# A change to a kernel

A Trainium2 kernel in Tile. Each change is traced through the code before it is run; then its result is given, and at the end why.

## The inputs

From the reference program:

~~~python
kernel_name = 'mk_cond_seq_d2_seqx_r2_6e005e'
~~~

The reference program's inputs, by name, type and shape:

~~~text
x: float32 [2, 2048, 512]
cond_1024: float32 [2, 512]
mask_BxSxSx11_ik0: int32 [2, 2048, 2048, 11]
L0_cond_Wq: float32 [512, 512]
L0_cond_bq: float32 [512]
L0_cond_Wk: float32 [512, 512]
L0_cond_bk: float32 [512]
L0_cond_Wv: float32 [512, 512]
L0_cond_bv: float32 [512]
L0_cond_Wo: float32 [512, 512]
L0_cond_bo: float32 [512]
L0_cond_Wln1: float32 [512, 1024]
L0_cond_bln1: float32 [1024]
L0_cond_Wln2: float32 [512, 1024]
L0_cond_bln2: float32 [1024]
L0_cond_W1: float32 [512, 2048]
L0_cond_b1: float32 [2048]
L0_cond_W2: float32 [2048, 512]
L0_cond_b2: float32 [512]
L1_cond_W_self: float32 [512, 1024]
L1_cond_b_self: float32 [512]
L1_cond_w_bias: float32 [11]
L1_cond_b_bias: float32 []
L1_cond_Wq: float32 [2, 512, 512]
L1_cond_bq: float32 [2, 512]
L1_cond_Wk: float32 [2, 512, 512]
L1_cond_bk: float32 [2, 512]
L1_cond_Wout: float32 [2, 16, 32, 512]
L1_cond_bout: float32 [2, 512]
~~~

## The kernel

This version passes the check below. Parts that the changes do not touch are left out, as marked.

~~~python
import math
from collections import deque
from contextlib import ExitStack, contextmanager
import concourse.bass as bass
import concourse.tile as tile
from concourse import mybir
from concourse.bass import ds, ts
from concourse.masks import make_identity
from concourse._compat import with_exitstack
F32 = mybir.dt.float32
F32R = mybir.dt.float32r
F16 = mybir.dt.float16
BF16 = mybir.dt.bfloat16
I32 = mybir.dt.int32
AF = mybir.ActivationFunctionType
ALU = mybir.AluOpType
AX = mybir.AxisListType
PSUM = bass.MemoryType.PSUM
DRAM = bass.MemoryType.DRAM
P = 128
B, S, D = 2, 2048, 512
KC = D // P
H, HD = 16, 32
NG = H // 4
FF = 2048
NFC = FF // P
NT = S // P
# ... lines 28 to 34 stand in the diff
NR = 4 * M
HC = 6
GR = 36
# ... lines 38 to 54 stand in the diff
    p1, f1 = p0 + 1, f0 + 1
    for s, c in ap.ap:
        if s and s % size == 0:
            p1 += (c - 1) * (s // size)
        else:
            f1 += (c - 1) * s
    f0, f1 = f0 * width, f1 * width
    if t.space == PSUM:
# ... lines 63 to 71 stand in the diff
        self.before = last.all if last is not None else ()
class Order:
    LATENCY = {"PE": dict(PE=0, ACT=230, DVE=290, POOL=270, SP=100),
               "ACT": dict(PE=280, ACT=150, DVE=155, POOL=180, SP=100),
# ... lines 76 to 81 left out
        self.data = 0.0
# ... lines 83 to 85 left out
    def add(self, engine, call, name, args, kw):
# ... lines 87 to 100 left out
        c, op.after = cost(engine, name, outs[0], ins, kw)
        op.cost += c
        op.kind = kind(engine, name, args, ins)
        def wait(other, read=False):
            if other is op:
                return
            if other.engine == engine and not other.after:
                late = self.LATENCY[engine][engine] if read else 0
            else:
                late = self.LATENCY[other.engine][engine] + other.after
            deps[other] = max(deps.get(other, 0), other.cost + late)
        for a, write in [(a, False) for a in ins] + [(a, True) for a in outs]:
# ... lines 113 to 117 left out
            for other in met:
                wait(other, not write)
            if write:
                for box, other in use.reads:
                    if meet(box, r):
                        wait(other)
# ... lines 124 to 128 left out
            if not met:
                for other in use.before:
                    wait(other)
# ... lines 132 to 138 left out
        op.engine, op.calls, op.cost, op.deps, op.start = engine, [], 0, {}, None
# ... lines 140 to 143 left out
    def flush(self):
# ... lines 145 to 147 left out
        def ready(op):
            t = max((d.start + late + (d.wait if late else 0) for d, late in op.deps.items()),
# ... lines 150 to 162 left out
        while len(done) < len(self.ops):
# ... lines 164 to 174 left out
            if op.kind is not None and op.kind != self.kind[e]:
                op.start += SWITCH[e]
                self.kind[e] = op.kind
# ... lines 178 to 186 stand in the diff
                if n.left == 0:
                    ready(n)
        done.sort(key=lambda op: (op.start, op.index))
# ... lines 190 to 196 stand in the diff
AHEAD = 100.0
LAUNCH, DONE = 1000.0, 1800.0
BANK = 2048
SWITCH = {"PE": 40.0, "ACT": 1283.0}
def kind(engine, name, args, ins):
    if engine == "PE":
# ... lines 203 to 214 stand in the diff
    if engine == "PE":
        wide = ins[0].dtype == F32
        return n * 0.4167 * (1 if not wide else 2 if name == "transpose" else 4) + 1, 0.0
    if engine == "ACT":
# ... lines 219 to 222 left out
    fast = name in ("tensor_copy", "tensor_scalar", "memset") and not psum
# ... lines 224 to 226 left out
        self.order, self.name, self.engine = order, name, engine
# ... lines 228 to 232 left out
class Slots:
    def __init__(self, order, pool, plan):
        self.order, self.pool, self.plan, self.turn = order, pool, plan, {}
    def __call__(self, tag, shape, dtype, name):
        ring = self.plan.get(tag, [tag])
        i = self.turn[tag] = self.turn.get(tag, -1) + 1
        slot = ring[i % len(ring)]
        t = self.pool.tile(shape, dtype, name=name, tag=slot)
        self.order.home[t.tensor.name] = slot
        return t
# ... lines 243 to 268 stand in the diff
        "kbd": ["l4", "l5", "l6", "l7"], "kv": ["l8"], "kh": ["m1_0", "m1_1"],
        "x2t": ["vf0", "vf1", "ab0", "ab1"], "oos": ["l0", "l1", "l2", "l3"], "sc": ["v0", "v1", "v2"],
        "rwr": ["v3"], "gar": ["h2"], "gmx": ["mv_0", "mv_1"], "gsm": ["tr_0", "tr_1"], "o": el[2:4],
# ... lines 272 to 278 left out
):
    nc = tc.nc
    const = ctx.enter_context(tc.tile_pool(name="const", bufs=1))
    dram = ctx.enter_context(tc.tile_pool(name="dram", bufs=1, space=DRAM))
    sb_pool = ctx.enter_context(tc.tile_pool(name="slots", bufs=1))
# ... lines 284 to 287 left out
    T, V, A, G, Q = (Engine(order, n, e) for n, e in (
        ("PE", nc.tensor), ("DVE", nc.vector), ("ACT", nc.scalar), ("POOL", nc.gpsimd),
        ("SP", nc.sync)))
    sb = Slots(order, sb_pool, places())
    bank = Slots(order, ps_pool, {"st": ["st0", "st1"], "ph": ["mx0", "mx1", "av"],
                                  "pg": ["mx0", "mx1", "av"]})
    def fixed(shape, name, dtype=F32):
        return const.tile(shape, dtype, name=name, tag=name)
    def load(t, src):
        Q.dma_start(out=t, in_=src)
        return t
    def copy(eng, dst, src):
        if eng is A:
            A.copy(dst, src)
        elif eng is G:
            G.tensor_scalar(dst, src, 1.0, 0.0, ALU.mult, ALU.add)
        else:
            V.tensor_copy(dst, src)
    def split(hi, lo, src, eh, el):
        copy(eh, hi, src)
        el.tensor_tensor(lo, src, hi.bitcast(F32), ALU.subtract)
    def mm3(acc, lh, ll, rh, rl, start, stop):
        T.matmul(acc, lhsT=lh, rhs=rh, start=start, stop=False)
        T.matmul(acc, lhsT=lh, rhs=rl, start=False, stop=False)
        T.matmul(acc, lhsT=ll, rhs=rh, start=False, stop=stop)
    kpf = lambda w: w.rearrange("(k p) f -> p k f", p=P)
    eps = fixed([P, 1], "eps")
    G.memset(eps, EPS)
    mods = fixed([P, 2, 2 * KC, B], "mods")
    qb_c = fixed([P, B, KC, 2], "qb_c")
    gsum = fixed([P, B * NT], "gsum")
# ... lines 319 to 333 stand in the diff
        return [load(sb(tag, [P, 2, D], F32, f"x_{b}_{tb}_{i}"),
                     x[b, tb * TB + i * TB // 2:tb * TB + (i + 1) * TB // 2, :]
                     .rearrange("(t p) f -> p t f", p=P)) for i in range(2)]
    order.on = True
    cond_t = load(fixed([P, KC, B], "cond_t"), condT)
    bln = [load(fixed([P, 2 * KC], f"bln{i}"), bc) for i, bc in enumerate((bln1C, bln2C))]
# ... lines 340 to 350 stand in the diff
            T.matmul(pm[:, 0:B], lhsT=w(k), rhs=cond_t[:, k, :], start=(k == 0),
                     stop=(k == KC - 1))
        yield
        V.tensor_scalar(mods[:, i, oc, :], pm[:, 0:B], bln[i][:, oc:oc + 1],
# ... lines 355 to 358 left out
    def up():
        i = n_up[0] = n_up[0] + 1
        i %= 6
        return halves[i // 2][:, i % 2, :] if i < 4 else \
            bank("av" if i == 4 else "misc", [P, TB], F32, f"up_{n_up[0]}")
    def misc():
        n_up[0] += 1
        return bank("misc", [P, TB], F32, f"misc_{n_up[0]}")
# ... lines 367 to 380 stand in the diff
        for i in range(n):
            st = sb("bn", [P, 6], F32, f"st_{name}_{i}")
            V.bn_stats(st, src(i))
            V.bn_aggr(mv[:, i, :], st)
# ... lines 385 to 389 left out
    def norm_block(ps, xt, ln, b, name, hi, lo, tag, stats=None, lows=(V, G)):
# ... lines 391 to 400 left out
        for c in range(KC):
            pt = ps()
            for t in range(4):
                T.transpose(pt[:, ts(t, P)], xt[t // 2][:, t % 2, ts(c, P)], ident)
            hf = sb(tag, [P, TB], F32, f"hf_{name}_{c}")
            A.activation(hf, pt, AF.Identity, bias=mods[:, ln, KC + c, b:b + 1],
# ... lines 407 to 420 stand in the diff
                side.popleft()()
        def product(operands):
            pp = ps()
# ... lines 424 to 431 left out
        def finish_q(g, pp, dst):
            o2 = sb("qk2", [P, 2, TB], F32R, f"q2_{b}_{tb}_{g}")
            A.activation(o2[:, 0, :], pp, AF.Identity, bias=bq_c[:, g:g + 1])
            V.scalar_tensor_tensor(o2[:, 1, :], pp, bq_c[:, g:g + 1],
                                   o2[:, 0, :].bitcast(F32), ALU.add, ALU.subtract)
            Q.dma_start(out=dst, in_=o2.bitcast(F32))
        def finish_k(g, pp, dst):
# ... lines 439 to 500 stand in the diff
            finish_v(t, vf)
            yield
        while side:
# ... lines 504 to 515 stand in the diff
                Q.dma_start(out=kst[i][j][3 * HD:KS, a].bitcast(F32), in_=ones)
    hl_p = [fixed([P, 32], f"hl_{i}", F32R) for i in range(2)]
    for i in range(2):
        G.memset(hl_p[i].bitcast(F32), 0.0)
# ... lines 520 to 525 stand in the diff
            Q.dma_start(out=dst[v * HD:(v + 1) * HD], in_=src[part])
    def load_queries(n, j):
        b, h = heads[n]
        put(qst[n % 2][j].bitcast(F32).rearrange("p a t -> p (a t)"),
# ... lines 530 to 546 stand in the diff
        return (0, *first[m]) if m < NU else (m // NU, m % NU // 2, m % 2)
    def pair_scores(m, c):
# ... lines 549 to 558 stand in the diff
        if n not in m2s:
            m2s[n] = sb("m2", [P, NT, 2], F32, f"m2_{n}")
        sums = sb("sums", [P, TB], BF16, f"sums_{m}")
        V.tensor_tensor_reduce(out=sums, in0=mxs.pop((m, 0)), in1=mxs.pop(m), scale=1.0,
                               scalar=-3.4e38, op0=ALU.add, op1=ALU.max,
                               accum_out=m2s[n][:, t, half:half + 1])
# ... lines 565 to 571 stand in the diff
        tr = sb("tr", [P, 32], F32, f"tr_{n}_{j}")
        V.transpose(tr, hl.bitcast(F32))
        rd = row_dram[n % 2 * 2 + j]
        Q.dma_start(out=rd, in_=tr)
        Q.dma_start(out=qst[n % 2][j].bitcast(F32)[3 * HD:KS].rearrange("v i t -> v (i t)")
                    .rearrange("v (j a c) -> v j a c", a=4, c=32),
                    in_=rd.rearrange("(a v j) c -> v j a c", a=4, v=4)[0:2])
    def scores(u):
        n, qb, kp = u // NU, u % NU // 8, u % 8
# ... lines 581 to 604 stand in the diff
    def weigh(u):
        n, qb, kp = u // NU, u % NU // 8, u % 8
        b, h = heads[n]
        g, hh = h // 4, h % 4
        eh, el = es.pop(u)
        if kp == 0:
            avs[0] = bank("av", [P, 4, VC], F32, f"av_{n}_{qb}")
        av = avs[0]
# ... lines 613 to 631 stand in the diff
        Q.dma_start(
            out=o_dram[b][g][ts(qb, TB), ts(hh, HD)].rearrange("(t p) f -> p t f", p=P), in_=o)
# ... lines 634 to 646 stand in the diff
    class Background:
        def __init__(self, steps, pace):
            self.steps, self.pace, self.due, self.n = steps, pace, 0.0, 0
        def step(self):
# ... lines 651 to 658 left out
    def attend(n, work=None):
        for u in range(n * NU, (n + 1) * NU):
# ... lines 661 to 664 left out
            if m < N:
                magnitude(m)
                pair_scores(m, 0)
                if u < NT // 2:
                    largest(m)
                    first_largest(NT + 2 * u)
                    first_largest(NT + 2 * u + 1)
                elif u == NT // 2:
                    largest_rows(0, 1)
                if m + 1 < N:
# ... lines 675 to 686 stand in the diff
            if work is not None:
                order.gate = gates.get(u - 2)
                work.step()
                order.gate = None
    wo = {}
    def output_weights():
# ... lines 693 to 698 stand in the diff
        ng = len(groups)
        def loaded(t):
            i, r = b * NTB + t // 4, ts(t % 4, P)
            ob = sb("ob" + tail, [P, ng, P], F32, f"ob_{b}_{groups[0]}_{t}")
# ... lines 703 to 741 left out
        for fc in range(KC):
# ... lines 743 to 759 left out
    h2 = {}
    def second_norm(ps, i, xtag, tag):
# ... lines 762 to 765 left out
        hi, lo = h2[i] = [], []
# ... lines 767 to 771 left out
    h1 = {}
    first = [(t, a) for t0 in (0, NT // 2) for a in range(2) for t in range(t0, t0 + NT // 2)]
    def first_largest(m):
        pair_scores(m, 1)
# ... lines 776 to 812 stand in the diff
    largest_rows(0, 0)
    scores(0)
# ... lines 815 to 821 stand in the diff
            yield
            for i in range(4):
                st = sb("bn", [P, 6], F32, f"st_b_{tb}_{i}")
                V.bn_stats(st, xt[i // 2][:, i % 2, :])
# ... lines 826 to 829 left out
        for tb in range(NTB):
# ... lines 831 to 835 left out
    work = Background(second_batch(), PACES[0])
    for n in range(half - 2):
        attend(n, work)
    work.rest()
    for n in range(half - 2, half):
        attend(n)
# ... lines 842 to 848 stand in the diff
    for n in range(half, 2 * half - 4):
        attend(n, work)
    work.rest()
# ... lines 852 to 861 stand in the diff
        n_up[0] += 1
        return bank("ph", [P, TB], F32, f"ph_{n_up[0]}")
    pairs = [bank("st", [P, 2, TB], F32, f"pairs_{i}") for i in range(2)]
    po = [pairs[i // 2][:, i % 2, :] for i in range(4)]
    def weight(shape, name):
        return sb("w", shape, F32R, name)
    w1h, w1l, w2h, w2l = [], [], [], []
# ... lines 869 to 878 stand in the diff
                        (w1h[j][:, k2, :], w1l[j][:, k2, :], kpf(W1)[:, k2, ts(j, 2 * P)]),
                        (w2h[j][:, a:a + 1, :], w2l[j][:, a:a + 1, :],
                         W2[ts(2 * j + a, P), :].rearrange("(o p) f -> p o f", o=1))):
                    r = load(sb("wr", list(h_.shape), F32, f"wr_{n}"), src)
# ... lines 883 to 927 left out
    RC = HC * M
    chunks = [(j, min(HC, H - j)) for j in range(0, H, HC)]
    NCH = len(chunks)
# ... lines 931 to 936 left out
    def folded():
# ... lines 938 to 944 left out
        def spill(dst, shape, src, eh, el):
            n_f[0] += 1
            both = sb("fs", [shape[0], 2, *shape[1:]], F32R, f"fs_{n_f[0]}")
            for v in range(2):
                t = both[:, v]
                if v == 0:
                    hi = t
# ... lines 952 to 981 left out
        for fc in range(KC):
# ... lines 983 to 994 left out
        for d in range(2):
# ... lines 996 to 1010 left out
            for b in range(B):
# ... lines 1012 to 1046 left out
                vf = sb("fv", [RC, D], F32, f"vof_{b}_{d}")
# ... lines 1048 to 1075 left out
    b2_b = load(sb("b2", [P, D], F32, "b2_b"), b2.partition_broadcast(P))
# ... lines 1077 to 1083 left out
    for i in range(B * NTB):
        hi, lo = h2.pop(i)
        nxt = second_norm(misc, i + 1, "x1", "hf_m") if i + 1 < B * NTB else None
        held = None
        gs = {}
        def mlp_out(fc):
            g2 = gs.pop(fc)
# ... lines 1091 to 1094 left out
            rt = load(sb("res", [P, D], F32, f"res_{i}_{t}"), x1_dram[i][ts(t, P), :])
            G.tensor_tensor(rt, rt, b2_b, ALU.add)
            return rt
        for fc in range(NFC):
# ... lines 1099 to 1105 left out
            if fc == NFC - 1 and nxt is not None:
                for _ in nxt:
                    pass
            if fc >= 2:
                mlp_out(fc - 2)
            gf = sb("gf", [P, TB], F32, f"gf_{i}_{fc}")
# ... lines 1112 to 1118 stand in the diff
            if i == 0:
                for _ in range(7):
                    next(out_work, None)
# ... lines 1122 to 1129 left out
        res = [residual(t) for t in range(4)]
# ... lines 1131 to 1136 left out
        for j, work in ((0, out_work), (NTB, lab_work), (B * NTB - 2, fold_work),
                        (B * NTB - 1, graph_work)):
# ... lines 1139 to 1165 left out
    rows = sb("w", [4, B, D], F32, "rows")
    for b in range(B):
        Q.dma_start(out=rows[0:1, b, :], in_=cond_dram[b:b + 1])
# ... lines 1169 to 1176 stand in the diff
        oo = sb("oos", [P, 2, 2, M], F32, f"oo2_{i}")
        Q.dma_start(out=oo.rearrange("p o d m -> p (o d m)"), in_=lab_dram[i])
        ga = gars[:, i % 4]
# ... lines 1180 to 1229 left out
        T.matmul(pp, lhsT=ga, rhs=rwr[:, b, :], start=False, stop=False)
# ... lines 1231 to 1238 left out
        Q.dma_start(out=out[b, ts(t, P), :], in_=o)
# ... lines 1240 to 1292 left out
~~~

## The check

Each version is built for the chip and then run in the instruction-level simulator with its race detector on. The run must end, and the outputs must be finite and agree with the reference within bounds. A version can fail by a data race, a semaphore race, a deadlock, NaN or inf, wrong values, a read of memory that it has not written, or a refusal by the build. The simulator fills memory that was never written with NaN and refuses most reads of bytes that still belong to an earlier tile. Tile gives a tile its slot at its first write; tiles of one tag take their slots in the order in which the code first writes them, while other ready work may be reordered; a deadlock over slots is found when the kernel is built.

## Change 1, to the kernel above

~~~diff
--- before.py
+++ after.py
@@ -28,7 +28,7 @@
 TB = 512
 NTB = S // TB
 NU = NTB * NT // 2
-VC = 1 + 3 * HD
+VC = 1 + 2 * HD
 M = 20
 L = 11
 HM = H * M
@@ -38,17 +38,26 @@
 SCALE = 1.0 / math.sqrt(HD)
 TOP = 14 * math.log(2.0) / SCALE
 EPS = 1e-5
-SHARES = (208, 736), (160, 768), (224, 960)
-PACES = 0.9, 0.33, 0.55
+SHARES = 656, 656, 656
+LOW, WEIGH = 6, 8
+PACES = 1.35, 0.33, 0.55
 NEG = 9000000000000000.0
 class Op:
     __slots__ = ("index", "engine", "calls", "kind", "cost", "after", "deps", "left", "next",
                  "start", "wait")
 def region(ap, home):
     t = ap.tensor
-    span = sum((c - 1) * s for s, c in ap.ap) + 1
     if isinstance(t, bass.DRamTensorHandle) or t.space == DRAM:
-        return t.name, (0, 1, ap.offset, ap.offset + span)
+        box, at = [], ap.offset
+        for k in range(len(t.shape)):
+            step = math.prod(t.shape[k + 1:])
+            i, at = divmod(at, step)
+            ext = sum((c - 1) * (s // step) for s, c in ap.ap
+                      if s and s >= step and (k == 0 or s < step * t.shape[k]))
+            box += [i, i + 1 + ext]
+            if i + ext >= t.shape[k]:
+                return t.name, tuple(v for n in t.shape for v in (0, n))
+        return t.name, tuple(box)
     size = math.prod(t.shape[1:])
     width = mybir.dt.size(ap.dtype)
     p0, f0 = divmod(ap.offset, size)
@@ -63,9 +72,9 @@
         return home[t.name], (0, P, f0 // BANK * BANK, -(-f1 // BANK) * BANK)
     return home.get(t.name, t.name), (p0, p1, f0, f1)
 def meet(a, b):
-    return a[0] < b[1] and b[0] < a[1] and a[2] < b[3] and b[2] < a[3]
+    return all(a[i] < b[i + 1] and b[i] < a[i + 1] for i in range(0, len(a), 2))
 def covers(a, b):
-    return a[0] <= b[0] and b[1] <= a[1] and a[2] <= b[2] and b[3] <= a[3]
+    return all(a[i] <= b[i] and b[i + 1] <= a[i + 1] for i in range(0, len(a), 2))
 class Use:
     def __init__(self, tile, last):
         self.tile, self.writes, self.reads, self.all = tile, [], [], set()
@@ -178,9 +187,10 @@
             self.free[e] = op.start + op.cost
             op.wait = 0
             if op.after:
-                begin = op.start + LAUNCH
+                late = 0.0 if e == "SP" else 690.0
+                begin = op.start + LAUNCH + late
                 op.wait = max(0.0, self.data - begin)
-                self.data = max(self.data, begin) + op.after - DONE
+                self.data = max(self.data, begin) + op.after - DONE - late
             done.append(op)
             for n in op.next:
                 n.left -= 1
@@ -190,7 +200,7 @@
         for op in done:
             for call, args, kw in op.calls:
                 ins = call(*args, **kw)
-                if op.after == 0:
+                if op.after == 0 or op.engine != "SP":
                     self.tc.keep_in_program_order(ins)
             op.calls = op.next = op.deps = None
         self.ops = []
@@ -203,12 +213,15 @@
         return ins[0].dtype in (F16, BF16)
     if engine == "ACT" and name == "activation":
         f = args[2]
-        return None if f in (AF.Identity, AF.Abs) else f
+        return None if f in (AF.Identity, AF.Relu, AF.Square) else f
     return None
 def cost(engine, name, out, ins, kw):
     n = math.prod(c for _, c in out.ap[1:])
     if name == "dma_start":
-        return 470.0, DONE + math.prod(c for _, c in out.ap) * mybir.dt.size(out.dtype) / 180
+        size = mybir.dt.size(out.dtype)
+        rate = 360 if out.ap[-1][1] * size >= 512 else 180
+        after = math.prod(c for _, c in out.ap) * size / rate
+        return (470.0, DONE + after) if engine == "SP" else (1040.0, DONE + 690.0 + after)
     pointers = sum(math.prod(c for _, c in a.ap[1:]) == 1 for a in ins) if n > 1 else 0
     n_in = max([n] + [math.prod(c for _, c in a.ap[1:]) for a in ins])
     psum = any(getattr(a.tensor, "space", None) == PSUM for a in ins)
@@ -243,26 +256,29 @@
 def places():
     w = lambda *ranges: [f"w{i}" for a, b in ranges for i in range(a, b)]
     h = lambda *ranges: [f"h{i}" for a, b in ranges for i in range(a, b)]
-    eh, el = [f"eh{i}" for i in range(5)], [f"el{i}" for i in range(4)]
+    eh, el = [f"eh{i}" for i in range(3)], [f"el{i}" for i in range(4)]
+    d = [f"d{i}" for i in range(4)]
     plan = {
-        "raw": w((0, 4), (17, 23)), "wqk": w((7, 9), (11, 13), (0, 4)), "wv": [f"v{i}" for i in range(4)],
-        "x_a": w((30, 32), (28, 30)), "vs_a": w((23, 24), (4, 5)), "hf_a": ["hf", "ab0"],
-        "kf_a": ["h8", "el3"], "hh0": h((0, 4)), "hl0": h((4, 8)), "hh1": eh[0:4],
-        "hl1": eh[4:5] + el[0:3],
-        "e": w((0, 5)), "va": w((17, 23)), "va_rest": ["l4", "l5"], "eh": eh, "el": el,
-        "ab": ["ab0", "ab1"], "sums": ["l0"], "os": ["l1", "l2"],
-        "vs": w((23, 24)), "bias": w((24, 25)), "qk2": w((25, 27)), "u2": w((27, 28)),
-        "wg": w((28, 30)), "x": w((30, 32)), "kf": ["h8"], "uf": ["h9"], "vf": ["vf0", "vf1"],
+        "raw": d, "raw_v": w((17, 19)), "wv": [f"v{i}" for i in range(4)], "wg_a": w((28, 30)),
+        "wg_b": w((17, 21)), "x_a": w((30, 32), (15, 17)), "vs_a": w((23, 25)),
+        "hf_a": ["hf", "ab0"], "kf_a": ["h8", "el3"], "hh0": h((0, 4)), "hl0": h((4, 8)),
+        "hp1": eh[0:3], "hl1": el[0:2], "ones": ["el2"],
+        "squares": ["l0"], "g_c": ["l1"], "g_b": ["l2"], "w2": ["vf0", "hf"], "bnd": ["h9"],
+        "mag": ["el3"], "part": ["w10"],
+        "e": d, "va": w((17, 21)), "va_rest": ["l2", "l3"], "eh": eh + w((24, 25)), "el": el,
+        "ab": ["ab0", "ab1"], "sums": ["l0"], "os": ["l4", "l5"],
+        "vs": w((23, 24)), "bv": ["vf1"], "bo": w((29, 30)), "qk2": w((25, 27)), "u2": ["h9"],
+        "wg": w((28, 30)), "x": w((30, 32)), "kf": ["h8"], "uf": ["l1"], "vf": ["vf0"],
         "m2": ["m2_0", "m2_1"], "m1": ["m1_0", "m1_1"], "tr": ["tr_0", "tr_1"],
         "rec": ["rec_0", "rec_1"], "mv": ["mv_0", "mv_1"], "rstd": ["rstd_0", "rstd_1"],
         "bn": ["bn_0", "bn_1"],
         "wo": [f"v{i}" for i in range(4)], "xr": ["vf0", "vf1"], "ob": ["h8", "h9"],
         "oo2": w((25, 27)), "x1_a": w((30, 32)), "ob_b": ["l9"], "oo2_b": ["v2"],
-        "w": w((23, 24), (27, 32), (17, 20), (13, 17), (5, 7), (9, 11), (24, 27), (7, 9),
-               (11, 13), (20, 23), (0, 5)),
-        "gh": h((0, 4), (8, 9)), "gl": h((4, 8), (9, 10)), "x1": ["v0", "v1"], "hf_m": ["hf", "v3"],
-        "wr": ["ab0", "ab1"] + el[2:4], "gf": eh[0:2], "g2h": eh[2:4], "g2l": el[0:2], "b2": eh[4:5],
-        "res": el[2:4] + ["ab0", "ab1"],
+        "w": w((23, 24), (28, 29), (30, 32), (17, 19), (13, 17), (5, 7), (9, 11), (25, 27),
+               (29, 30), (7, 9), (11, 13), (19, 21), (24, 25)),
+        "dw": d, "gh": h((0, 4), (8, 9)), "gl": h((4, 8), (9, 10)), "x1": ["v0", "v1"],
+        "hf_m": ["hf", "v3"], "wr": ["ab0", "ab1"] + el[2:4], "gf": el[0:2], "g2": eh[0:2],
+        "b2": eh[2:3], "res": el[2:4] + ["ab0", "ab1"],
         "wbl": ["l0"], "ai": ["l1", "vf0", "vf1"], "af": ["l2"], "cv": ["l3"], "lab1": ["l4", "l5", "l6", "l7"],
         "cvt": ["l8"], "oo": ["l9"],
         "fw": ["vf0", "vf1"], "fv": ["ab0", "ab1"], "fs": ["v2"], "mm": ["l0", "l1", "l2", "l3"],
@@ -319,15 +335,17 @@
     x40 = fixed([P, KC, B, M], "x40")
     qk_dram = [[dram.tile([2, D, S], F32, name=f"qk_{b}_{w}", tag=f"qk_{b}_{w}")
                 for w in range(2)] for b in range(B)]
-    ud_dram = [[dram.tile([2, 2, D, TB], F32, name=f"ud_{b}_{j}", tag=f"ud_{b}_{j}")
-                for j in range(NTB // 2)] for b in range(B)]
-    v_dram = [dram.tile([S, H * VC], BF16, name=f"v_{b}", tag=f"v_{b}") for b in range(B)]
+    ud_dram = [dram.tile([2, D, S // 2], F32, name=f"ud_{b}", tag=f"ud_{b}") for b in range(B)]
+    h_dram = [dram.tile([2, KC, P, TB], F32, name=f"h_{tb}", tag=f"h_{tb}") for tb in range(NTB)]
+    v_dram = [dram.tile([S, H * VC], F16, name=f"v_{b}", tag=f"v_{b}") for b in range(B)]
     o_dram = [[dram.tile([S, P], F32, name=f"o_{b}_{g}", tag=f"o_{b}_{g}")
                for g in range(NG)] for b in range(B)]
     x1_dram = [dram.tile([TB, D], F32, name=f"x1_{i}", tag=f"x1_{i}") for i in range(B * NTB)]
     x2_dram = [dram.tile([TB, D], F32, name=f"x2_{i}", tag=f"x2_{i}") for i in range(B * NTB)]
     lab_dram = [dram.tile([P, 4 * M], F32, name=f"lab_{i}", tag=f"lab_{i}") for i in range(B * NT)]
-    w_dram = [dram.tile([2, P, KC, D], F32, name=f"w_{n}", tag=f"w_{n}") for n in range(2)]
+    w_dram = [[dram.tile([P, 2 * KC * P], F32, name=f"w_{n}_{g}", tag=f"w_{n}_{g}")
+               for g in range(NG)] for n in range(2)]
+    vmul_dram = dram.tile([1, D], F32, name="vmul_row", tag="vmul_row")
     cond_dram = dram.tile([B, D], F32, name="cond_row", tag="cond_row")
     row_dram = [dram.tile([P, 32], F32, name=f"row_{n}", tag=f"row_{n}") for n in range(4)]
     def load_x(b, tb, tag):
@@ -340,11 +358,14 @@
     bq_c = load(fixed([P, KC], "bq_c"), bqC)
     bk_c = load(fixed([P, KC], "bk_c"), bkC)
     x_next = load_x(0, 0, "x_a")
-    raw = lambda src, name: [load(sb("raw", [P, 2, D], F32, f"{name}_{i}"), src[:, 2 * i:2 * i + 2, :])
-                             for i in range(2)]
-    w_ln = [raw(kpf(Wln1)[:, :, ts(hf, D)], f"wln_{hf}") for hf in range(2)]
-    w_raw = [raw(kpf(w), f"wraw_{n}") for n, w in enumerate((Wq, Wk, Wv))]
-    bv_b = load(sb("bias", [P, D], F32, "bv_b"), bv.partition_broadcast(P))
+    def raw(src, name):
+        t = load(sb("raw", [P, KC, D], F32, name), kpf(src))
+        return [t[:, 2 * i:2 * i + 2] for i in range(2)]
+    w_ln = [raw(Wln1[:, ts(hf, D)], f"wln_{hf}") for hf in range(2)]
+    w_raw = [raw(w, f"wraw_{n}") for n, w in enumerate((Wq, Wk))]
+    w_raw.append([load(sb("raw_v", [P, 2, D], F32, f"wraw_v{i}"), kpf(Wv)[:, 2 * i:2 * i + 2])
+                  for i in range(2)])
+    bv_b = load(sb("bv", [P, D], F32, "bv_b"), bv.partition_broadcast(P))
     b1_c = load(fixed([P, NFC], "b1_c"), b1C)
     def modulation(i, oc, w, pm):
         for k in range(KC):
@@ -367,14 +388,57 @@
     for oc in range(2 * KC):
         for _ in modulation(0, oc, lambda k: w_ln[oc // KC][k // 2][:, k % 2, ts(oc % KC, P)], up()):
             pass
-    w_qkv = []
-    for n in range(3):
-        parts = [[sb("wv" if n == 2 else "wqk", [P, 2, D], F32R, f"w{n}_{v}_{i}") for i in range(2)]
-                 for v in range(2)]
-        for k in range(KC):
-            split(parts[0][k // 2][:, k % 2], parts[1][k // 2][:, k % 2], w_raw[n][k // 2][:, k % 2],
-                  A, G)
-        w_qkv.append(parts)
+    squares = sb("squares", [P, 2 * KC * B], F32, "squares")
+    V.tensor_tensor(squares, mods[:, 0].rearrange("p o b -> p (o b)"),
+                    mods[:, 0].rearrange("p o b -> p (o b)"), ALU.mult)
+    g_c = sb("g_c", [P, KC], F32, "g_c")
+    V.tensor_reduce(g_c, squares.rearrange("p (u k b) -> p k u b", u=2, b=B), AX.XY, ALU.add)
+    g_b = sb("g_b", [P, KC, P], BF16, "g_b")
+    V.tensor_copy(g_b, g_c.unsqueeze(2).to_broadcast([P, KC, P]))
+    bound = up()
+    for i in range(2):
+        w2 = sb("w2", [P, 2, D], BF16, f"wv2_{i}")
+        A.activation(w2, w_raw[2][i], AF.Square)
+        for k in range(2):
+            T.matmul(bound, lhsT=g_b[:, 2 * i + k, :], rhs=w2[:, k, :], start=(i + k == 0),
+                     stop=(i + k == 2))
+    bnd = sb("bnd", [P, D], F32, "bnd")
+    A.activation(bnd, bound, AF.Sqrt, scale=1024.0)
+    mag = sb("mag", [P, D], F32, "mag")
+    V.scalar_tensor_tensor(mag, bv_b, -1.0, bv_b, ALU.mult, ALU.max)
+    V.tensor_tensor(bnd, bnd, mag, ALU.add)
+    V.tensor_scalar(bnd, bnd, 2.0 ** -40, None, ALU.max)
+    part = sb("part", [P, 2, D], I32, "part")
+    V.tensor_scalar(part[:, 0], bnd.bitcast(I32), 0x7F800000, None, ALU.bitwise_and)
+    V.tensor_scalar(part[:, 1], bnd.bitcast(I32), 0x7F800000, 0x7F800000, ALU.bitwise_xor,
+                    ALU.bitwise_and)
+    V.tensor_scalar(mag, part[:, 0].bitcast(F32), 2.0 ** -14, None, ALU.mult)
+    Q.dma_start(out=vmul_dram, in_=mag[0:1])
+    vmul = load(fixed([P, KC], "vmul"), vmul_dram.rearrange("o (g p) -> p (o g)", p=P))
+    V.tensor_scalar(bnd, part[:, 1].bitcast(F32), 2.0 ** 13, None, ALU.mult)
+    V.tensor_tensor(bv_b, bv_b, bnd, ALU.mult)
+    for i in range(2):
+        V.tensor_tensor(w_raw[2][i], w_raw[2][i], bnd.unsqueeze(1).to_broadcast([P, 2, D]), ALU.mult)
+    def split_weights(n, g, tag):
+        t = sb(tag, [P, 2, KC, P], F32R, f"w{n}_{g}")
+        for i in range(2):
+            k2 = slice(2 * i, 2 * i + 2)
+            split(t[:, 0, k2], t[:, 1, k2], w_raw[n][i][:, :, ts(g, P)], A, G)
+        return t
+    def store_weights(n, g, t):
+        Q.dma_start(out=w_dram[n][g], in_=t.bitcast(F32).rearrange("p v k c -> p (v k c)"))
+    w_first = [split_weights(n, 0, "wg_a") for n in range(2)]
+    w_v = [[sb("wv", [P, 2, D], F32R, f"wv_{v}_{i}") for i in range(2)] for v in range(2)]
+    for k in range(KC):
+        split(w_v[0][k // 2][:, k % 2], w_v[1][k // 2][:, k % 2], w_raw[2][k // 2][:, k % 2], A, G)
+    def later_weights():
+        for n in range(2):
+            store_weights(n, 0, w_first[n])
+            yield
+        for g in range(1, NG):
+            for n in range(2):
+                store_weights(n, g, split_weights(n, g, "wg_b"))
+                yield
     def statistics(src, n, name, mv=None, rs=None):
         mv = sb("mv", [P, n, 2], F32, f"mv_{name}") if mv is None else mv
         rs = sb("rstd", [P, n], F32, f"rs_{name}") if rs is None else rs
@@ -407,14 +471,29 @@
                          scale=mods[:, ln, c, b:b + 1])
             split(hi(c), lo(c), hf, V, lows[c % 2])
             yield HOLD if c == 0 else None
+    def features(b, tb, p, name):
+        if p:
+            f = [sb("hp1", [P, 2, TB], F32R, f"hp_{b}_{tb}_{i}") for i in range(3)]
+            f = [t[:, i] for t in f for i in range(2)]
+            f += [sb("hl1", [P, TB], F32R, f"hl_{b}_{tb}_{i}") for i in range(2)]
+            return f[0:KC], f[KC:]
+        return [[sb(f"h{v}{p}", [P, TB], F32R, f"h{v}_{b}_{tb}_{c}{name}") for c in range(KC)]
+                for v in "hl"]
     def first_norm(b, tb, ps, xt, fast, to, stats=None):
-        p = tb % 2 if fast else 0
-        to[b, tb] = [[sb(f"h{v}{p}", [P, TB], F32R, f"h{v}_{b}_{tb}_{c}") for c in range(KC)]
-                     for v in "hl"]
+        to[b, tb] = features(b, tb, tb % 2 if fast else 0, "")
         hi, lo = to[b, tb]
         yield from norm_block(ps, xt, 0, b, f"a{b}_{tb}", lambda c: hi[c], lambda c: lo[c],
                               "hf_a" if fast else "hf", stats)
-    def project(b, tb, ps, hi, lo, fast, then=None):
+        if fast:
+            for v in range(2):
+                for c in range(KC):
+                    Q.dma_start(out=h_dram[tb][v, c], in_=to[b, tb][v][c].bitcast(F32))
+    def reload(tb, to, name):
+        to[0, tb] = features(0, tb, 0, name)
+        for c in range(KC):
+            for v in range(2):
+                Q.dma_start(out=to[0, tb][v][c].bitcast(F32), in_=h_dram[tb][v, c])
+    def project(b, tb, ps, hi, lo, fast, groups=range(NG), values=True):
         side = deque()
         def aside():
             if side:
@@ -439,62 +518,51 @@
             kf = sb("kf_a" if fast else "kf", [P, TB], F32, f"kf_{b}_{tb}_{g}")
             A.activation(kf, pp, AF.Identity, bias=bk_c[:, g:g + 1])
             o2 = sb("qk2", [P, 2, TB], F32R, f"k2_{b}_{tb}_{g}")
-            uf = sb("uf", [P, 2, TB // 2], F32, f"uf_{b}_{tb}_{g}")
-            u2 = sb("u2", [P, 2, 2, TB // 2], F32R, f"u2_{b}_{tb}_{g}")
+            uf = sb("uf", [P, TB // 2], F32, f"uf_{b}_{tb}_{g}")
+            u2 = sb("u2", [P, 2, TB // 2], F32R, f"u2_{b}_{tb}_{g}")
             def one():
                 split(o2[:, 0, :], o2[:, 1, :], kf, V, V)
                 Q.dma_start(out=dst, in_=o2.bitcast(F32))
             def two():
-                for v, op in enumerate((ALU.add, ALU.subtract)):
-                    (V if fast else G).tensor_tensor(uf[:, v, :], kf[:, 0:TB // 2],
-                                                     kf[:, TB // 2:TB], op)
+                (V if fast else G).tensor_tensor(uf, kf[:, TB // 2:TB], kf[:, 0:TB // 2],
+                                                 ALU.subtract)
             def three():
                 copy(V, u2[:, 0], uf)
             def four():
-                G.tensor_tensor(u2[:, 1], uf, u2[:, 0].bitcast(F32), ALU.subtract)
-                for v in range(2):
-                    Q.dma_start(
-                        out=ud_dram[b][tb // 2][v][:, ts(g, P), ts(tb % 2, TB // 2)]
-                        .rearrange("c p t -> p c t"), in_=u2[:, v].bitcast(F32))
+                (V if fast else G).tensor_tensor(u2[:, 1], uf, u2[:, 0].bitcast(F32), ALU.subtract)
+                Q.dma_start(out=ud_dram[b][:, ts(g, P), ts(tb, TB // 2)]
+                            .rearrange("v p t -> p v t"), in_=u2.bitcast(F32))
             side.extend((one, two, three, four))
-        for g in range(NG):
+        for g in groups:
             for w in range(2):
                 if fast:
-                    wgh, wgl = ([h[:, k % 2, ts(g, P)] for k in range(KC) for h in [part[k // 2]]]
-                                for part in w_qkv[w])
+                    wg = w_first[w]
                 else:
                     wg = sb("wg", [P, 2, KC, P], F32R, f"wg_{b}_{tb}_{g}_{w}")
-                    for v in range(2):
-                        Q.dma_start(out=wg[:, v].bitcast(F32), in_=w_dram[w][v][:, :, ts(g, P)])
-                    wgh, wgl = ([wg[:, v, k, :] for k in range(KC)] for v in range(2))
+                    Q.dma_start(out=wg.bitcast(F32).rearrange("p v k c -> p (v k c)"),
+                                in_=w_dram[w][g])
+                wgh, wgl = ([wg[:, v, k, :] for k in range(KC)] for v in range(2))
                 for pp in product(lambda k: (wgh[k], wgl[k], hi[k], lo[k])):
                     yield
                 dst = qk_dram[b][w][:, ts(g, P), ts(tb, TB)].rearrange("v p t -> p v t")
                 (finish_k if w else finish_q)(g, pp, dst)
                 yield
-        if then is not None:
-            while side:
-                aside()
-            then()
         def finish_v(t, vf):
-            vs = sb("vs_a" if fast else "vs", [P, H, VC], BF16, f"vs_{b}_{tb}_{t}")
+            vs = sb("vs_a" if fast else "vs", [P, H, VC], F16, f"vs_{b}_{tb}_{t}")
             v3 = vf.rearrange("p (h d) -> p h d", d=HD)
-            def part(n):
-                to = vs[:, :, 1 + n * HD:1 + (n + 1) * HD]
-                copy(A if n < 2 or not fast else V, to, v3)
-                if n == 0:
-                    G.memset(vs[:, :, 0:1], 1.0)
-                if n < 2:
-                    (V if fast and n else G).tensor_tensor(v3, v3, to, ALU.subtract)
-                else:
-                    Q.dma_start(out=v_dram[b][tb * TB + t * P:tb * TB + (t + 1) * P, :],
-                                in_=vs.rearrange("p h c -> p (h c)"))
-            for n in range(3):
-                side.append(lambda n=n: part(n))
-        for t in range(4):
+            def high():
+                copy(A, vs[:, :, 1:1 + HD], v3)
+                G.memset(vs[:, :, 0:1], 1.0)
+            def low():
+                (V if fast else G).tensor_tensor(vs[:, :, 1 + HD:VC], v3, vs[:, :, 1:1 + HD],
+                                                 ALU.subtract)
+                Q.dma_start(out=v_dram[b][tb * TB + t * P:tb * TB + (t + 1) * P, :],
+                            in_=vs.rearrange("p h c -> p (h c)"))
+            side.extend((high, low))
+        for t in range(4 if values else 0):
             for pp in product(lambda k: (hi[k][:, ts(t, P)], lo[k][:, ts(t, P)],
-                                         w_qkv[2][0][k // 2][:, k % 2, :],
-                                         w_qkv[2][1][k // 2][:, k % 2, :])):
+                                         w_v[0][k // 2][:, k % 2, :],
+                                         w_v[1][k // 2][:, k % 2, :])):
                 yield
             vf = sb("vf", [P, D], F32, f"vf_{b}_{tb}_{t}")
             V.tensor_tensor(vf, pp, bv_b, ALU.add)
@@ -504,12 +572,15 @@
             aside()
             yield
     KS = 3 * HD + 2
-    kst, qst, ust = [None, None], [None, None], [None, None]
+    VT = 7
+    kst, qst, ust = [None] * 3, [None, None], [None, None]
     def stacks(i):
-        for s, n, name in ((kst, KS, "kst"), (qst, KS, "qst"), (ust, 3 * HD, "ust")):
-            s[i] = [sb(f"w{dict(kst=5, qst=9, ust=13)[name] + 2 * i + j}", [n, 2, TB], F32R,
-                       f"{name}_{i}_{j}") for j in range(2)]
-        ones = sb("uf", [2, TB], F32, f"ones_{i}")
+        at = ((5, 6), (7, 8), (15, 16))[i]
+        kst[i] = [sb(f"w{n}", [KS, 2, TB], F32R, f"kst_{i}_{n}") for n in at]
+        if i < 2:
+            qst[i] = [sb(f"w{9 + 2 * i + j}", [KS, 2, TB], F32R, f"qst_{i}_{j}") for j in range(2)]
+            ust[i] = sb(f"w{13 + i}", [3 * HD, 2, TB], F32R, f"ust_{i}")
+        ones = sb("ones", [2, TB], F32, f"ones_{i}")
         G.memset(ones, 1.0)
         for j in range(2):
             for a in range(2):
@@ -520,6 +591,7 @@
     heads = [(b, h) for b in range(B) for h in range(H)]
     N = len(heads) * NU
     gates = {}
+    pe = {}
     va, m2s, sts, es, avs, mxs = {}, {}, {}, {}, {}, {}
     def put(dst, src, low):
         for v, part in enumerate((0, 1, 0) if low == 1 else (0, 0, 1)):
@@ -530,17 +602,17 @@
             qk_dram[b][0][:, ts(h, HD), ts(j, 2 * TB)], 2)
     def load_keys(n, j):
         b, h = heads[n]
-        put(kst[n % 2][j].bitcast(F32).rearrange("p a t -> p (a t)"),
+        put(kst[n % 3][j].bitcast(F32).rearrange("p a t -> p (a t)"),
             qk_dram[b][1][:, ts(h, HD), ts(j, 2 * TB)], 1)
-    def load_sums(n, j):
+    def load_differences(n, j, both=False):
         b, h = heads[n]
-        put(ust[n % 2][j].bitcast(F32), ud_dram[b][j][:, :, ts(h, HD), :]
-            .rearrange("v c p t -> v p c t"), 1)
+        t = slice(j * TB, (j + 1 + both) * TB)
+        put(ust[n % 2].bitcast(F32).rearrange("p j t -> p (j t)")[:, t], ud_dram[b][:, ts(h, HD), t], 1)
     def load_values(b, g):
-        va[b, g] = [sb("va" if i < 3 else "va_rest", [P, min(5, NT - 5 * i), 4 * VC], BF16,
-                       f"va_{b}_{g}_{i}") for i in range(4)]
+        va[b, g] = [sb("va" if i < 2 else "va_rest", [P, min(VT, NT - VT * i), 4 * VC], F16,
+                       f"va_{b}_{g}_{i}") for i in range(-(-NT // VT))]
         for i, t in enumerate(va[b, g]):
-            r = slice(5 * i * P, min(5 * i + 5, NT) * P)
+            r = slice(VT * i * P, min(VT * i + VT, NT) * P)
             Q.dma_start(out=t, in_=v_dram[b][r, g * 4 * VC:(g + 1) * 4 * VC]
                         .rearrange("(t p) c -> p t c", p=P))
     def piece(m):
@@ -549,10 +621,11 @@
         n, t, half = piece(m)
         mxs[m, c] = bank(f"mx{c}", [P, TB], F32, f"mx{c}_{m}")
         T.matmul(mxs[m, c], lhsT=qst[n % 2][t // 8][0:3 * HD, t % 8 // 4, ts(t % 4, P)],
-                 rhs=ust[n % 2][half][:, c], start=True, stop=True)
+                 rhs=ust[n % 2][:, half] if c else kst[n % 3][half][0:3 * HD, :, 0:TB // 2],
+                 start=True, stop=True)
     def magnitude(m):
         ab = sb("ab", [P, TB], F32, f"ab_{m}")
-        A.activation(ab, mxs.pop((m, 1)), AF.Abs)
+        A.activation(ab, mxs.pop((m, 1)), AF.Relu)
         mxs[m] = ab
     def largest(m):
         n, t, half = piece(m)
@@ -565,7 +638,7 @@
     def largest_rows(n, j):
         m1 = sb("m1", [P, 8], F32, f"m1_{n}_{j}")
         V.tensor_reduce(m1, m2s[n][:, j * 8:(j + 1) * 8, :], AX.X, ALU.max)
-        V.tensor_scalar(m1, m1, -0.5, TOP, ALU.mult, ALU.add)
+        V.tensor_scalar(m1, m1, -1.0, TOP, ALU.mult, ALU.add)
         hl = hl_p[j]
         V.tensor_copy(hl[:, 0:8], m1)
         V.tensor_tensor(hl[:, 8:16], m1, hl[:, 0:8].bitcast(F32), ALU.subtract)
@@ -581,24 +654,25 @@
         st = sts[u] = bank("st", [P, 2, TB], F32, f"st_{u}")
         for a in range(2):
             kt = 2 * kp + a
-            T.matmul(st[:, a, :], lhsT=kst[n % 2][kt // 8][:, kt % 8 // 4, ts(kt % 4, P)],
+            T.matmul(st[:, a, :], lhsT=kst[n % 3][kt // 8][:, kt % 8 // 4, ts(kt % 4, P)],
                      rhs=qst[n % 2][qb // 2][:, qb % 2], start=True, stop=True)
     def shares(u):
         return SHARES[0 if u < (H - 2) * NU else 1 if u < N - NU else 2]
     def exponents(u):
-        e = es[u] = sb("e", [P, 2 * TB], F32, f"e_{u}")
+        if u % 2 == 0:
+            pe[u // 2] = sb("e", [P, 2, 2 * TB], F32, f"e_{u}")
+        e = es[u] = pe[u // 2][:, u % 2]
         gates[u] = A.activation(e, sts.pop(u).rearrange("p a q -> p (a q)"), AF.Exp, scale=SCALE)
-    def high_parts(u):
-        e = es[u]
-        eh = sb("eh", [P, 2 * TB], F16, f"eh_{u}")
-        ca = shares(u)[0]
-        copy(A, eh[:, 0:ca], e[:, 0:ca])
-        copy(G, eh[:, ca:], e[:, ca:])
-        es[u] = e, eh
+    def high_parts(p):
+        e = pe.pop(p)
+        eh = sb("eh", [P, 2, 2 * TB], F16, f"eh_{p}")
+        G.dma_start(out=eh, in_=e)
+        for a in range(2):
+            es[2 * p + a] = e[:, a], eh[:, a]
     def low_parts(u):
         e, eh = es[u]
         el = sb("el", [P, 2 * TB], F16, f"el_{u}")
-        cd = shares(u)[1]
+        cd = shares(u)
         G.tensor_tensor(el[:, cd:], e[:, cd:], eh[:, cd:], ALU.subtract)
         V.tensor_tensor(el[:, 0:cd], e[:, 0:cd], eh[:, 0:cd], ALU.subtract)
         es[u] = eh, el
@@ -613,19 +687,19 @@
         with order.together("PE"):
             for a in range(2):
                 kt = 2 * kp + a
-                v = va[b, g][kt // 5][:, kt % 5, hh * VC:(hh + 1) * VC]
+                v = va[b, g][kt // VT][:, kt % VT, hh * VC:(hh + 1) * VC]
                 for q in range(4):
                     qs = slice(a * TB + q * P, a * TB + (q + 1) * P)
                     T.matmul(av[:, q, :], lhsT=eh[:, qs], rhs=v,
                              start=(kp == 0 and a == 0 and q == 0), stop=False,
                              skip_group_check=True)
-                    T.matmul(av[:, q, 0:1 + 2 * HD], lhsT=el[:, qs], rhs=v[:, 0:1 + 2 * HD],
+                    T.matmul(av[:, q, 0:1 + HD], lhsT=el[:, qs], rhs=v[:, 0:1 + HD],
                              start=False, stop=(kp == 7 and a == 1 and q == 3),
                              skip_group_check=True)
         if kp < 7:
             return
         o = sb("os", [P, 4, HD], F32, f"os_{n}_{qb}")
-        V.tensor_reduce(o, av[:, :, 1:VC].rearrange("p q (v d) -> p q d v", v=3), AX.X, ALU.add)
+        V.tensor_reduce(o, av[:, :, 1:VC].rearrange("p q (v d) -> p q d v", v=2), AX.X, ALU.add)
         rec = sb("rec", [P, 4], F32, f"rec_{n}_{qb}")
         V.reciprocal(rec, av[:, :, 0])
         V.tensor_tensor(o, o, rec.unsqueeze(2).to_broadcast([P, 4, HD]), ALU.mult)
@@ -634,13 +708,12 @@
     def loads(u):
         n, i = u // NU, u % NU
         if n + 2 < len(heads):
-            for j in range(2):
-                if i == 16 * j + 3:
-                    load_sums(n + 2, j)
-                if i == 16 * j + 15:
-                    load_queries(n + 2, j)
-        if 0 < n < len(heads) - 1 and i in (0, 2):
-            load_keys(n + 1, i // 2)
+            if i == 9:
+                load_differences(n + 2, 0, both=True)
+            if i in (1, 5):
+                load_keys(n + 2, i // 4)
+            if i in (15, 31):
+                load_queries(n + 2, i // 16)
         if n % 4 == 3 and n + 1 < len(heads) and i == 1:
             b, h = heads[n + 1]
             load_values(b, h // 4)
@@ -675,12 +748,12 @@
                     pair_scores(m + 1, 1)
                 if u >= NT // 2:
                     largest(m)
-            if u >= 1:
-                high_parts(u - 1)
-            if u >= 2:
-                low_parts(u - 2)
-            if u >= 4:
-                weigh(u - 4)
+            if u % 2 == 0 and u:
+                high_parts(u // 2 - 1)
+            if u >= LOW:
+                low_parts(u - LOW)
+            if u >= WEIGH:
+                weigh(u - WEIGH)
             if m < N and i in (NU // 2 - 1, NU - 1):
                 largest_rows(n + 1, i // (NU // 2))
             loads(u)
@@ -693,6 +766,7 @@
         for g in range(NG):
             t = wo[g] = sb("wo", [P, 2, D], F32R, f"wo_{g}")
             r = load(sb("xr", [P, D], F32, f"wo_raw_{g}"), Wo[ts(g, P), :])
+            G.tensor_scalar(r, r, vmul[:, g:g + 1], None, ALU.mult)
             split(t[:, 0], t[:, 1], r, G, G)
             yield
     def output(ps, b, groups, bo_b, tail=""):
@@ -776,37 +850,38 @@
         pair_scores(m, 0)
         magnitude(m)
         largest(m)
-    def early():
-        stacks(0)
-        for f in (load_sums, load_queries, load_keys):
-            f(0, 0)
-    def late():
-        for f in (load_sums, load_queries, load_keys):
-            f(0, 1)
-        stacks(1)
-        for f in (load_sums, load_queries, load_keys):
-            for j in range(2):
-                f(1, j)
-    def and_next(work, beside, every):
+    def early(j):
+        for n in range(2):
+            for f in (load_differences, load_queries, load_keys):
+                f(n, j)
+    def beside(work, others, every):
         for i, _ in enumerate(work):
             if i % every == every - 1:
-                next(beside, None)
-        for _ in beside:
-            pass
-    and_next(first_norm(0, 0, up, x_next, True, h1), iter(()), 1)
+                for other in others:
+                    next(other, None)
+        for other in others:
+            for _ in other:
+                pass
+    def norm(tb):
+        return first_norm(0, tb, up, load_x(0, tb, "x_a"), True, h1)
+    def some(tb, groups, values):
+        return project(0, tb, up, *h1[0, tb], True, groups, values)
+    beside(first_norm(0, 0, up, x_next, True, h1), (), 1)
+    weights = later_weights()
     for tb in range(NTB):
-        more = tb + 1 < NTB
-        beside = first_norm(0, tb + 1, up, load_x(0, tb + 1, "x_a"), True, h1) if more else iter(())
-        and_next(project(0, tb, up, *h1.pop((0, tb)), True, {1: early, 3: late}.get(tb)), beside, 6)
+        beside(some(tb, (0,), False), (), 1)
         if tb == 0:
-            for n in range(2):
-                for v in range(2):
-                    for i in range(2):
-                        Q.dma_start(out=w_dram[n][v][:, 2 * i:2 * i + 2, :],
-                                    in_=w_qkv[n][v][i].bitcast(F32))
+            for i in range(2):
+                stacks(i)
+        if tb % 2:
+            early(tb // 2)
+        beside(some(tb, (), True), (norm(tb + 1),) if tb + 1 < NTB else (), 2)
+        for _ in range(2):
+            next(weights, None)
         if tb == 2:
             for m in range(NT // 2):
                 first_largest(m)
+    stacks(2)
     load_values(0, 0)
     for m in range(NT // 2, NT):
         first_largest(m)
@@ -815,7 +890,14 @@
     scores(1)
     pair_scores(NU, 1)
     half = len(heads) // 2
+    def first_rest():
+        for groups in ((1,), (2, 3)):
+            for tb in range(NTB):
+                reload(tb, h1, f"_{groups[0]}")
+                yield
+                yield from project(0, tb, misc, *h1.pop((0, tb)), False, groups, False)
     def second_batch():
+        yield from first_rest()
         mv, rs = fixed([P, NT, 2], "mv_all"), fixed([P, NT], "rs_all")
         for tb in range(NTB):
             xt = load_x(1, tb, "x")
@@ -842,7 +924,7 @@
     def first_output():
         yield from later_setup(misc)
         yield from output_weights()
-        bo_b = first_output.bo_b = load(sb("bias", [P, D], F32, "bo_b"), bo.partition_broadcast(P))
+        bo_b = first_output.bo_b = load(sb("bo", [P, D], F32, "bo_b"), bo.partition_broadcast(P))
         yield from output(misc, 0, range(NG), bo_b)
         yield from second_norm(misc, 0, "x1_a", "hf")
     work = Background(first_output(), PACES[1])
@@ -852,10 +934,10 @@
     work = Background(output(misc, 1, range(NG - 1), first_output.bo_b), PACES[2])
     for n in range(2 * half - 4, 2 * half):
         attend(n, work)
-    high_parts(N - 1)
-    low_parts(N - 2)
-    low_parts(N - 1)
-    for u in range(N - 4, N):
+    high_parts(N // 2 - 1)
+    for u in range(N - WEIGH, N):
+        if u + WEIGH - LOW < N:
+            low_parts(u + WEIGH - LOW)
         weigh(u)
     work.rest()
     def ps_h():
@@ -869,10 +951,16 @@
     def mlp_weights():
         n = 0
         for j in range(NFC // 2):
-            w1h.append(weight([P, KC, 2 * P], f"w1h_{j}"))
-            w1l.append(weight([P, KC, 2 * P], f"w1l_{j}"))
-            w2h.append(weight([P, 2, D], f"w2h_{j}"))
-            w2l.append(weight([P, 2, D], f"w2l_{j}"))
+            if j < NFC // 2 - 2:
+                w1 = [weight([P, KC, 2 * P], f"w1_{v}_{j}") for v in range(2)]
+                w2 = [weight([P, 2, D], f"w2_{v}_{j}") for v in range(2)]
+            else:
+                t = sb("dw", [P, 2, KC, 2 * P], F32R, f"w1_{j}")
+                w1 = [t[:, v] for v in range(2)]
+                t = sb("dw", [P, 2, 2, D], F32R, f"w2_{j}")
+                w2 = [t[:, v] for v in range(2)]
+            for to, w in ((w1h, w1[0]), (w1l, w1[1]), (w2h, w2[0]), (w2l, w2[1])):
+                to.append(w)
             for a in range(2):
                 k2 = slice(2 * a, 2 * a + 2)
                 for h_, l_, src in (
@@ -1112,7 +1200,8 @@
             order.gate = last_exp
             last_gelu = A.activation(gf, ph, AF.Gelu, bias=b1_c[:, fc:fc + 1])
             order.gate = None
-            g2 = gs[fc] = [sb(f"g2{v}", [P, TB], F32R, f"g2{v}_{i}_{fc}") for v in "hl"]
+            t = sb("g2", [P, 2, TB], F32R, f"g2_{i}_{fc}")
+            g2 = gs[fc] = t[:, 0], t[:, 1]
             split(g2[0], g2[1], gf, V, V)
             if nxt is not None and held is None:
                 held = next(nxt, None)
@@ -1169,8 +1258,12 @@
         Q.dma_start(out=rows[1:4, b, :], in_=brows)
     V.tensor_copy(rwr[0:4], rows)
     V.tensor_tensor(rwr[32:36], rows, rwr[0:4].bitcast(F32), ALU.subtract)
-    x2h = [weight([P, 2, KC, P], f"x2h_{i}") for i in range(4)]
-    wtt = [weight([RC, 2, NCH, P], f"wtt_{i}") for i in range(4)]
+    x2h, wtt = [], []
+    for i in range(2):
+        t = sb("dw", [P, 2, 2, KC, P], F32R, f"x2h_{i}")
+        x2h += [t[:, j] for j in range(2)]
+        t = sb("dw", [RC, 2, 2, NCH, P], F32R, f"wtt_{i}")
+        wtt += [t[:, j] for j in range(2)]
     def graph_load(i):
         b, t = i // NT, i % NT
         x2t = load(sb("x2t", [P, D], F32, f"x2_{i}"), x2_dram[i // 4][ts(i % 4, P), :])
~~~

### Trace

1. Hunks, in order.
- Constants: `VC` 97 to 65, one share per phase, `LOW=6`, `WEIGH=8`, paces.
- `region`, `meet`, `covers`: one interval per DRAM dimension.
- Scheduler: separate cost and kept order for DMAs not issued by SP.
- `places`: `d0..d3` hold `raw`, `e`, `dw`; `eh` is 3 slots plus w24; many tags move.
- DRAM: `ud_dram`, `h_dram`, F16 `v_dram`, `w_dram` per group, `vmul_dram`.
- Setup: power-of-two scaling of Wv and bv, `later_weights`.
- `features`, `reload`, `project(groups, values)`.
- Stacks: three `kst`, one `ust` per parity; `va` of 7 key tiles.
- Maximum by `Relu`; `high_parts` is a GPSIMD DMA over a pair.
- `weigh`, `loads`, `attend`, startup, `first_rest`, tail.
- MLP weights, `g2` and graph tiles are repacked.

2. `region`. For `vmul_dram` [1,512] read as `"o (g p) -> p (o g)"`, the last dimension gives 127 + 3*128 = 511, box 0..512, which is exact. A merged pattern that overruns a dimension returns the whole tensor. Can such a wide write drop an older write through `covers`? It first meets and waits on that write, so order stays transitive. Closed.

3. Scaling. With exponent E, `part[:, 0]` is 2^E. The XOR and AND leave field 255-(E+127), which is 2^(1-E). `mag` is 2^(E-14) and `bnd` is 2^(14-E), with product 1. Does v overflow F16? The shift and scale norms give sqrt(512)*sqrt(2)*norm, which is `scale=1024.0` under the square root, plus |bv|. Scaled v stays below 2^15. BF16 rounding is far inside the factor of two that is left. `Wo` rows take `vmul[:, g:g + 1]`, the value for column 128g+p, so the scale cancels. Zero is excluded by `2.0 ** -40`.

4. The bound matmul has start at i+k=0 and stop at i+k=2, four products. `squares` is ordered (u k b), as `mods[:, 0]` is. `bound` is one 2 KiB half from `up()` and is read before another `up()` follows. `part` (4096 B) in w10 ends before `qst_0_1` takes w10.

5. Setup lifetimes. `raw` makes 4 tiles in d0..d3; Wq and Wk live until `later_weights` ends. That generator has 2 + 3*2 = 8 yields, and four trips call it twice, so all 8 bodies run before `e`. `raw_v` in w17, w18 is last read by the `w_v` split, before `wg_b`. `w_first` (w28, w29) ends before `wg`. `bv_b` stays in vf1, and `vf` now uses vf0 only.

6. `features` with p=1: 3 tiles give 6 slices, 4 high and 2 low, plus 2 `hl1`, so 4 low. `norm(tb+1)` uses the other parity. `h_dram[tb]` is stored at the end of each norm, and `beside` drains it. `reload` reads the same [v, c] cells into fresh `hh0`/`hl0` tiles.

7. Startup. `early(0)` follows group 0 at tb=1. Differences 0..511 are tb 0 and 1, and queries and keys 0..1023 likewise; both are written. `first_largest(0..7)` at tb=2 needs t<8, half 0 only. `stacks(2)` takes w15, w16 after the last `x_a` read.

8. Maximum. `kst[...][0:96, :, 0:256]` is the first half of each of two blocks. `ust[:, half]` holds second minus first in the same order. a + relu(b-a) is max(a,b), and `-1.0` replaces `-0.5`. The moving operand is [96,2,256] against output [128,512]: 512 columns and one bank. The printed lines do not show whether the builder wants matching ranks; the sizes agree.

9. Rings in attention. Pair p of `e` is written at u=2p, 2p+1 and last read by `low_parts(2p+1)` at u=2p+7; the slot returns at 2p+8. `exponents` itself is called in left-out lines; the old `high_parts(u - 1)` at u fits a call at u. `eh` pair p is written at 2p+2, last read by `weigh(2p+1)` at 2p+9, and reused at 2p+10. `el` lives from u+6 to u+8 in 4 slots. Middle trip u=100: high pair 49, low 94 (pair 47, cast at u=96), weigh 92. All are present.

10. Tail. Before it, the highest cast pair is N/2-2, low is N-7 and weigh is N-9. The tail casts N/2-1, then low N-6..N-1 against weigh N-8..N-1. Each low part precedes its weigh and at most three `el` are live.

11. `G.dma_start(out=eh, in_=e)` casts F32 to F16. The Trainium skill's DMA page allows a cast during DMA only from GpSimd, which this is. Both sides are [P,2,1024] in SBUF. Tile orders its completion against the DVE and Pool reads.

12. Stacks. Head n loads keys of n+2 into `kst[(n+2)%3]`, last used by head n-1, whose scores are issued. `ust[n%2]` is free at i=9, since head n's pair scores ran in head n-1. Queries at i=15 and 31 come after the scores that read that half, with scores about two units ahead.

13. Are group 1 rows written before head 4 reads them? Head 2 reads at u=65 (first half) and u=69 (second half), about 88 and 93 background steps at 1.35. Per block, group 1 costs 1 + 2(y+1) + up to 4, with y yields per product. y=4 gives 60, y=6 gives 76, y=8 gives 92. Group 2 is needed by u=197, about 266 steps; y=8 gives 256 in all, group 3 included. `product` and the step body are left out, so y is not known. The old budget of 14*32*0.9 = 403 for four blocks with 12 products each allows y near 6 at most if the pace was set to fit. Batch 1 is covered by `work.rest()`. Closed only as likely.

14. Values. `va` makes 7+7+2 tiles, two in the 4-slot ring and one in `va_rest`. The next group loads at head n%4==3 into the other two slots while weigh still reads the old ones. Columns: ones 0, high 1..32, low 33..64. `el` meets 0..32, and the reduction has v=2.

15. MLP. The `w` ring counts 1+1+2+2+4+2+2+2+1+2+2+2+1 = 24, equal to 6*4. The last two j use four `dw` tiles of 8192 B. `rows` is index 46, w20 in the ring of 24. x2h is 8192 B and wtt 6144 B. `g2` (4096 B) fits eh0, eh1, and `mlp_out(fc - 2)` precedes the new tile.

16. Space. The w slots go from 32 to 24, which is 32768 B less. d adds 4*8192 = 32768. eh goes from 5*2048 to 3*4096, +2048 B. Growth is small; the total cannot be formed.

17. Builder rules. The `vmul` load has a last dimension of stride 128, 512 single-element descriptors. It is slow, and the Trainium skill states no refusal. The bitwise operations pair integer immediates with I32 operands.

18. Weighing: no certain fault was found. The riskiest access is the read of group 1 rows of `qk_dram` at head 2. The lines that close it are `PACES = 1.35` and the order ((1,), (2, 3)) in `first_rest`. Remaining doubt is in the builder's treatment of the three-dimensional moving operand and the strided load. The forecast is a pass.

Verdict before the run: it passes the check (chance of passing: 73 in 100).

### Result

The version passed the check.

## Why change 1 passed

A near version deadlocked:

~~~text
DeadlockException: Deadlock detected!
Tile hh_0_1_0_1_611 (needed by I-11529, InstDMACopy from kernel.py::202) is waiting for a slot of tag 'h0' of pool 'slots' (bufs=1); all of that tag's slots are held by hh_0_0_0_1_442.
Tile hl_0_1_0_1_615 (needed by I-11547, InstDMACopy from kernel.py::202) is waiting for a slot of tag 'h4' of pool 'slots' (bufs=1); all of that tag's slots are held by hl_0_0_0_1_446.
Tile hh_0_1_1_1_612 (needed by I-11572, InstDMACopy from kernel.py::202) is waiting for a slot of tag 'h1' of pool 'slots' (bufs=1); all of that tag's slots are held by hh_0_0_1_1_443.
[cut]
~~~

From that version to this one:

~~~diff
--- before.py
+++ after.py
@@ -277,5 +277,5 @@
         "w": w((23, 24), (28, 29), (30, 32), (17, 19), (13, 17), (5, 7), (9, 11), (25, 27),
                (29, 30), (7, 9), (11, 13), (19, 21), (24, 25)),
-        "w8": d, "gh": h((0, 4), (8, 9)), "gl": h((4, 8), (9, 10)), "x1": ["v0", "v1"],
+        "dw": d, "gh": h((0, 4), (8, 9)), "gl": h((4, 8), (9, 10)), "x1": ["v0", "v1"],
         "hf_m": ["hf", "v3"], "wr": ["ab0", "ab1"] + el[2:4], "gf": el[0:2], "g2": eh[0:2],
         "b2": eh[2:3], "res": el[2:4] + ["ab0", "ab1"],
@@ -956,7 +956,7 @@
                 w2 = [weight([P, 2, D], f"w2_{v}_{j}") for v in range(2)]
             else:
-                t = sb("w8", [P, 2, KC, 2 * P], F32R, f"w1_{j}")
+                t = sb("dw", [P, 2, KC, 2 * P], F32R, f"w1_{j}")
                 w1 = [t[:, v] for v in range(2)]
-                t = sb("w8", [P, 2, 2, D], F32R, f"w2_{j}")
+                t = sb("dw", [P, 2, 2, D], F32R, f"w2_{j}")
                 w2 = [t[:, v] for v in range(2)]
             for to, w in ((w1h, w1[0]), (w1l, w1[1]), (w2h, w2[0]), (w2l, w2[1])):
@@ -1261,7 +1261,7 @@
     x2h, wtt = [], []
     for i in range(2):
-        t = sb("w8", [P, 2, 2, KC, P], F32R, f"x2h_{i}")
+        t = sb("dw", [P, 2, 2, KC, P], F32R, f"x2h_{i}")
         x2h += [t[:, j] for j in range(2)]
-        t = sb("w8", [RC, 2, 2, NCH, P], F32R, f"wtt_{i}")
+        t = sb("dw", [RC, 2, 2, NCH, P], F32R, f"wtt_{i}")
         wtt += [t[:, j] for j in range(2)]
     def graph_load(i):
~~~

`Slots` looks each tag up with `self.plan.get(tag, [tag])`, so a tag with no plan entry is its own slot. A plan key spelled like a bare slot name therefore redirects every tile that uses that name directly.

`stacks(1)` builds `sb(f"w{n}", ...)` for n = 7, 8, and its second tile asks for tag `w8`. With the key `"w8": d`, that tile takes `d0`, the first slot of the ring. It holds keys for heads 1, 4, ... 31, so its last use comes in the last head. The first `e` pair also takes `d0`. Scores of the later heads stand behind exponents that cannot get their slot, which is a cycle.

Naming the key `dw` leaves `w8` to `kst` and `d0` to `d3` free after the raw weights.

The printed message names only `h0`, `h4` and `h1`, waited for by reloaded feature tiles. That these are background work stopped behind the cycle, and that the pair is `kst_1_8` against `e_0`, is likely; the list is cut. The renamed key is the only difference between the versions, so the collision is the cause. The rule comes from the code of `Slots`; that Tile reports the cycle comes from the message.

The trace in hindsight. The forecast was right. Recounting found one false reason, in step 12: head 0's pair scores do not all run before head 0, since `first_largest(NT + 2 * u)` and its partner run at u = 0 to 7. The conclusion stands, because `load_differences(n + 2, 0, both=True)` comes at i = 9, after them. The slot counts in steps 5, 9, 10, 15 and 16 come out the same, but none compared plan keys with the tags built by `f"w{n}"`. Steps 5 and 9 treat the d slots as shared only by `raw`, `e` and later `dw`; that was true, yet the name rule that makes it true was not tested. Step 13 rested on left-out code and a guess at y from the old pace. Step 9 placed `exponents` from left-out lines. The pass settles, for the simulator, step 8's operand ranks, step 13's order, step 16's space and step 17's load. Nothing was run on a chip.

To carry over. When a change adds or renames a key in a slot plan, compare it with every tag passed directly or built from a format string, because a match moves a long-lived tile into another ring.
